# A change to a kernel

A Trainium2 kernel in Tile for eight cores. Each change is traced through the code before it is run; then its result is given, and at the end why.

## The inputs

From the reference program:

~~~python
kernel_name = 'mk_cond_seq_d2_seqx_r4_2e5cb8'
~~~

The reference program's inputs, by name, type and shape, before any split over the cores:

~~~text
x: bfloat16 [2, 1024, 256]
cond_2048: bfloat16 [2, 512]
mask_BxS_ff1: bfloat16 [2, 1024]
mask_BxSx1_fk1: bfloat16 [2, 1024, 1]
L0_cond_norm_w: bfloat16 [256]
L0_cond_norm_b: bfloat16 [256]
L0_cond_q_w: bfloat16 [256, 256]
L0_cond_q_b: bfloat16 [256]
L0_cond_k_w: bfloat16 [256, 256]
L0_cond_k_b: bfloat16 [256]
L0_cond_v_w: bfloat16 [256, 256]
L0_cond_v_b: bfloat16 [256]
L0_cond_emb_w: bfloat16 [512, 512]
L0_cond_emb_b: bfloat16 [512]
L0_cond_sb_norm_w: bfloat16 [256]
L0_cond_sb_norm_b: bfloat16 [256]
L0_cond_out_w: bfloat16 [256, 256]
L0_cond_out_b: bfloat16 [256]
L1_cond_ln_w: bfloat16 [256]
L1_cond_ln_b: bfloat16 [256]
L1_cond_Wq: bfloat16 [256, 256]
L1_cond_bq: bfloat16 [256]
L1_cond_Wk: bfloat16 [256, 256]
L1_cond_bk: bfloat16 [256]
L1_cond_Wv: bfloat16 [256, 256]
L1_cond_bv: bfloat16 [256]
L1_cond_W_emb: bfloat16 [512, 512]
L1_cond_b_emb: bfloat16 [512]
L1_cond_ln2_w: bfloat16 [256]
L1_cond_ln2_b: bfloat16 [256]
L1_cond_W_out: bfloat16 [256, 256]
L1_cond_b_out: bfloat16 [256]
~~~

## The kernel

This version passes the check below. Lines that stand in the diff are not repeated here, as marked.

~~~python
# ... lines 1 to 3 stand in the diff
OP = mybir.AluOpType
AX = mybir.AxisListType
F32 = mybir.dt.float32
I32 = mybir.dt.int32
BF = mybir.dt.bfloat16
EPS = 1e-5
SHIFT = 24.0
GROUPS = [list(range(8))]
def input_shard_spec():
    return {
        "x": ("core_a", None, None),
        "cond_2048": ("core_a", None),
# ... lines 16 to 21 stand in the diff
    pid_sp = nc.sync.partition_id()
    pid_dve = nc.vector.partition_id()
    ctab = np.zeros((128, 134), np.float32)
    ctab[:, 0:128] = np.eye(128)
# ... lines 26 to 67 stand in the diff
        for k, ap_ in [("cond", ins["cond_2048"][0])] + [(k, ins[k][:]) for k in [
                "L0_cond_emb_b", "L0_cond_sb_norm_w", "L0_cond_sb_norm_b",
                "L1_cond_ln_w", "L1_cond_ln_b", "L1_cond_bq", "L1_cond_b_emb", "L1_cond_ln2_w", "L1_cond_ln2_b"]]:
            n = ap_.shape[0] // 128
# ... lines 72 to 328 stand in the diff
~~~

## The check

Each version is built for the chip and then run in the instruction-level simulator with its race detector on. The run must end, and the outputs must be finite and agree with the reference within bounds. A version can fail by a data race, a semaphore race, a deadlock, NaN or inf, wrong values, a read of memory that it has not written, or a refusal by the build. The simulator fills memory that was never written with NaN and refuses most reads of bytes that still belong to an earlier tile. Tile gives a tile its slot at its first write; tiles of one tag take their slots in the order in which the code first writes them, while other ready work may be reordered; a deadlock over slots is found when the kernel is built. The race detector takes semaphore waits and drains, with what follows from them, as order. Queue order serves between TensorE's matmuls and transposes, except in the row-tile case below; on another engine it does not order a compute instruction's write after an earlier compute instruction's read, whatever the distance. It also counts as data races, when nothing orders them, two engines on one PSUM bank and 32-partition quadrant, reads included; two matmuls from different row tiles of one tiling mode into one bank and quadrant; and two Pool instructions in which different Q7 cores both read or both write the same 16 partitions, the cores being counted from each operand's start partition. A wait on an engine's compute instruction covers its earlier compute instructions. Most reads of SBUF or PSUM bytes last written under another tensor's name are refused, padding included.

## Change 1, to the kernel above

~~~diff
--- before.py
+++ after.py
@@ -1,3 +1,4 @@
+import ml_dtypes
 import numpy as np
 from concourse import bass, mybir
 AF = mybir.ActivationFunctionType
@@ -16,6 +17,17 @@
         "mask_BxS_ff1": ("core_a", None),
         "mask_BxSx1_fk1": ("core_a", None, None),
     }
+def run(*gens):
+    res = [None] * len(gens)
+    live = list(range(len(gens)))
+    while live:
+        for i in list(live):
+            try:
+                next(gens[i])
+            except StopIteration as e:
+                res[i] = e.value
+                live.remove(i)
+    return res
 def kernel(tc, ins, outs):
     nc = tc.nc
     x, out = ins["x"], outs[0]
@@ -26,42 +38,45 @@
     for p in range(128):
         ctab[p, 128 + (p // 16) % 2] = 1.0
         ctab[p, 130 + p // 32] = 1.0
-    const_dram = nc.inline_tensor(ctab, name="ctab")
+    const_dram = nc.inline_tensor(ctab.astype(ml_dtypes.bfloat16), name="ctab")
     with (
         tc.sbuf_pool(name="w", bufs=1) as wp,
         tc.sbuf_pool(name="a", bufs=2) as ap,
         tc.psum_pool(name="pss", bufs=2) as pss,
-        tc.psum_pool(name="psa", bufs=1) as psa,
+        tc.psum_pool(name="psa", bufs=2) as psa,
         tc.psum_pool(name="psm", bufs=2) as psm,
     ):
         def bank(name, dt=F32):
             return psm.tile([128, 512] if dt == F32 else [128, 1024], dt, name=name, tag="m")
-        xall = wp.tile([128, 8, 256], BF, name="xall")
-        xown = wp.tile([128, 2, 256], BF, name="xown")
-        xv = x[0].rearrange("(t p) d -> p t d", p=128)
-        own = x[0, bass.ds((pid_sp & 3) * 256, 256), :].rearrange("(t p) d -> p t d", p=128)
-        ctf = wp.tile([128, 134], F32, name="ctf")
-        nc.gpsimd.dma_start(out=ctf[:], in_=const_dram[:, :])
-        rows1 = wp.tile([4, 256], BF, name="rows1")
-        for i, k in enumerate(["L0_cond_norm_w", "L0_cond_norm_b", "L0_cond_q_b", "L0_cond_k_b"]):
-            nc.gpsimd.dma_start(out=rows1[i:i + 1, :], in_=ins[k][:].unsqueeze(0))
-        def wload(name, eng, nk):
-            n = ins[name].shape[1]
-            t = wp.tile([128, nk, n], BF, name="w_" + name)
-            eng.dma_start(out=t[:], in_=ins[name][:, :].rearrange("(c p) n -> p c n", p=128))
+        def abank(name):
+            return psa.tile([128, 512], F32, name=name, tag="acc")
+        def sbank(name, dt=F32):
+            return pss.tile([128, 2, 512] if dt == F32 else [128, 2, 1024], dt, name=name, tag="s")
+        wq = wp.tile([128, 2, 256], BF, name="wq")
+        wk = wp.tile([128, 2, 256], BF, name="wk")
+        wv = wp.tile([128, 2, 256], BF, name="wv")
+        ct = wp.tile([128, 134], BF, name="ct")
+        pcv = lambda w: w.rearrange("(c p) n -> p c n", p=128)
+        nc.gpsimd.dma_start(out=ct[:], in_=const_dram[:, :])
+        nc.gpsimd.dma_start(out=wq[:], in_=pcv(ins["L0_cond_q_w"][:, :]))
+        nc.gpsimd.dma_start(out=wk[:], in_=pcv(ins["L0_cond_k_w"][:, :]))
+        nc.gpsimd.dma_start(out=wv[:], in_=pcv(ins["L0_cond_v_w"][:, :]))
+        ident, par, ind = ct[:, 0:128], ct[:, 128:130], ct[:, 130:134]
+        rows1 = wp.tile([22, 128], BF, name="rows1")
+        for i, k in enumerate(["L0_cond_norm_w", "L0_cond_norm_b", "L0_cond_q_b"]):
+            nc.sync.dma_start(out=rows1[2 * i:2 * i + 2, :], in_=ins[k][:].rearrange("(c p) -> c p", p=128))
+        xq = [wp.tile([128, 2, 256], BF, name=f"xq{i}") for i in range(4)]
+        for t in range(2):
+            nc.sync.dma_start(out=xq[0][:, t, :], in_=x[0, bass.ds((pid_sp & 3) * 256 + 128 * t, 128), :])
+        for i in range(2):
+            nc.sync.dma_start(out=rows1[6 + 8 * i:14 + 8 * i, :], in_=ins["mask_BxS_ff1"][0].rearrange("(t p) -> t p", p=128))
+        for i in range(1, 4):
+            nc.sync.dma_start(out=xq[i][:], in_=x[0, bass.ds(((pid_sp + i) & 3) * 256, 256), :].rearrange("(t p) d -> p t d", p=128))
+        def brow(name):
+            t = wp.tile([128, 256], BF, name="b_" + name)
+            nc.sync.dma_start(out=t[:], in_=ins[name][:].partition_broadcast(128))
             return t
-        nc.scalar.dma_start(out=xall[:, 0:2, :], in_=xv[:, 0:2, :])
-        wk = wload("L0_cond_k_w", nc.scalar, 2)
-        nc.sync.dma_start(out=xown[:], in_=own)
-        wq = wload("L0_cond_q_w", nc.sync, 2)
-        wv = wload("L0_cond_v_w", nc.sync, 2)
-        nc.sync.dma_start(out=xall[:, 2:8, :], in_=xv[:, 2:8, :])
-        vb = wp.tile([1, 256], BF, name="vb")
-        nc.sync.dma_start(out=vb[:], in_=ins["L0_cond_v_b"][:].unsqueeze(0))
-        mrow = wp.tile([8, 128], BF, name="mrow")
-        nc.sync.dma_start(out=mrow[:], in_=ins["mask_BxS_ff1"][0].rearrange("(t p) -> t p", p=128))
-        m1row = wp.tile([2, 128], BF, name="m1row")
-        nc.sync.dma_start(out=m1row[:], in_=ins["mask_BxSx1_fk1"][0, bass.ds((pid_sp & 3) * 256, 256), 0].rearrange("(t p) -> t p", p=128))
+        vb = brow("L0_cond_v_b")
         rows2 = wp.tile([26, 128], BF, name="rows2")
         r = 0
         rix = {}
@@ -72,257 +87,351 @@
             nc.sync.dma_start(out=rows2[r:r + n, :], in_=ap_.rearrange("(c p) -> c p", p=128))
             rix[k] = r
             r += n
-        we0 = wload("L0_cond_emb_w", nc.sync, 4)
-        wo0 = wload("L0_cond_out_w", nc.sync, 2)
-        wkv1 = wp.tile([128, 2, 512], BF, name="wkv1")
-        nc.sync.dma_start(out=wkv1[:, :, 0:256], in_=ins["L1_cond_Wk"][:, :].rearrange("(c p) n -> p c n", p=128))
-        nc.sync.dma_start(out=wkv1[:, :, 256:512], in_=ins["L1_cond_Wv"][:, :].rearrange("(c p) n -> p c n", p=128))
-        wq1 = wload("L1_cond_Wq", nc.sync, 2)
-        we1 = wload("L1_cond_W_emb", nc.sync, 4)
-        wo1 = wload("L1_cond_W_out", nc.sync, 2)
-        brow = wp.tile([1, 1024], BF, name="brow")
-        for i, k in enumerate(["L0_cond_out_b", "L1_cond_bk", "L1_cond_bv", "L1_cond_b_out"]):
-            nc.sync.dma_start(out=brow[:, 256 * i:256 * i + 256], in_=ins[k][:].unsqueeze(0))
-        ident = wp.tile([128, 128], BF, name="ident")
-        nc.vector.tensor_copy(ident[:], ctf[:, 0:128])
-        ones = wp.tile([1, 128], BF, name="ones")
-        nc.vector.memset(ones[:], 1.0)
-        nshift = wp.tile([128, 1], F32, name="nshift")
-        nc.vector.memset(nshift[:], -SHIFT)
+        m1row = wp.tile([2, 128], BF, name="m1row")
+        nc.sync.dma_start(out=m1row[:], in_=ins["mask_BxSx1_fk1"][0, bass.ds((pid_sp & 3) * 256, 256), 0].rearrange("(t p) -> t p", p=128))
+        def wload(name, nk):
+            t = wp.tile([128, nk, ins[name].shape[1]], BF, name="w_" + name)
+            nc.sync.dma_start(out=t[:], in_=pcv(ins[name][:, :]))
+            return t
+        we0 = wload("L0_cond_emb_w", 4)
+        wo0 = wload("L0_cond_out_w", 2)
+        ob0 = brow("L0_cond_out_b")
+        we1 = wload("L1_cond_W_emb", 4)
+        wk1 = wload("L1_cond_Wk", 2)
+        wv1 = wload("L1_cond_Wv", 2)
+        wq1 = wload("L1_cond_Wq", 2)
+        bv1 = brow("L1_cond_bv")
+        wo1 = wload("L1_cond_W_out", 2)
+        bo1 = brow("L1_cond_b_out")
+        act0 = wp.tile([1, 1], F32, name="act0")
+        nc.vector.memset(act0[:], 0.0)
+        nc.scalar.activation(act0[:], act0[:], AF.Exp)
         vt = wp.tile([128, 8, 16, 17], BF, name="vt")
-        nc.gpsimd.memset(vt[:, :, :, 16:17], 1.0)
         v1 = wp.tile([128, 2, 8, 33], BF, name="v1")
-        nc.gpsimd.memset(v1[:, :, :, 32:33], 1.0)
-        def cols_of(rows, nrow, name):
-            pt = bank("pt_" + name, BF)
-            nc.tensor.transpose(pt[:, 0:nrow], rows, ident[0:nrow, 0:nrow])
-            c = wp.tile([128, nrow], F32, name="c_" + name)
-            nc.vector.tensor_copy(c[:], pt[:, 0:nrow])
-            return c
-        def rsqrt_eps(var, k, name):
-            ve = ap.tile([128, k], F32, name="ve_" + name, tag=f"ve{k}")
-            hv = ap.tile([128, k], F32, name="hv_" + name, tag=f"hv{k}")
-            si = ap.tile([128, k], I32, name="si_" + name, tag=f"si{k}")
-            yi = ap.tile([128, k], I32, name="yi_" + name, tag=f"yi{k}")
-            nc.vector.tensor_scalar(ve[:], var, EPS, None, OP.add)
-            nc.vector.tensor_scalar(si[:], ve[:].bitcast(I32), 1, None, OP.logical_shift_right)
-            nc.vector.tensor_scalar(yi[:], si[:], -1.0, float(0x5F3759DF), OP.mult, OP.add)
-            nc.vector.tensor_scalar(hv[:], ve[:], -0.5, None, OP.mult)
+        def g_rstd(src, name):
+            s6 = ap.tile([128, 6], F32, name="s6_" + name, tag="s6", bufs=4)
+            mv = ap.tile([128, 2], F32, name="mv_" + name, tag="mv", bufs=8)
+            ve = ap.tile([128, 1], F32, name="ve_" + name, tag="ve", bufs=4)
+            hv = ap.tile([128, 1], F32, name="hv_" + name, tag="hv", bufs=4)
+            yi = ap.tile([128, 1], I32, name="yi_" + name, tag="yi", bufs=4)
+            nc.vector.bn_stats(s6[:], src)
+            yield
+            nc.vector.bn_aggr(mv[:], s6[:])
+            yield
+            nc.vector.tensor_scalar(ve[:], mv[:, 1:2], EPS, None, OP.add)
+            yield
+            nc.vector.tensor_scalar(hv[:], mv[:, 1:2], EPS, -0.5, OP.add, OP.mult)
+            nc.vector.tensor_scalar(yi[:], ve[:].bitcast(I32), -0.5, float(0x5F3759DF), OP.mult, OP.add)
+            yield
             y = yi[:].bitcast(F32)
-            for it in range(3):
-                a = ap.tile([128, k], F32, name=f"na{it}_" + name, tag=f"na{it}{k}")
-                y2 = ap.tile([128, k], F32, name=f"ny{it}_" + name, tag=f"ny{it}{k}")
-                nc.vector.tensor_tensor(a[:], y, y, OP.mult)
-                nc.vector.tensor_tensor(a[:], a[:], hv[:], OP.mult)
+            for it in range(2):
+                a = ap.tile([128, 1], F32, name=f"na{it}_" + name, tag="na", bufs=4)
+                y2 = ap.tile([128, 1], F32, name=f"ny{it}_" + name, tag=f"ny{it}", bufs=8)
+                nc.vector.scalar_tensor_tensor(a[:], y, hv[:], y, OP.mult, OP.mult)
+                yield
                 nc.vector.scalar_tensor_tensor(y2[:], a[:], 1.5, y, OP.add, OP.mult)
+                yield
                 y = y2[:]
-            return y
-        def stats(src, T, name):
-            mv = ap.tile([128, T, 2], F32, name="mv_" + name, tag=f"mv{T}")
-            for t in range(T):
-                s6 = ap.tile([128, 6], F32, name=f"s6_{name}{t}", tag=f"s6_{t}")
-                nc.vector.bn_stats(s6[:], src(t))
-                nc.vector.bn_aggr(mv[:, t, :], s6[:])
-            return mv, rsqrt_eps(mv[:, :, 1], T, name)
-        def norm(src, mv, rs, t, eng, name):
-            xh = ap.tile([128, 256], BF, name="xh_" + name, tag="xh", bufs=4)
-            eng.tensor_scalar(xh[:], src, mv[:, t, 0:1], rs[:, t:t + 1], OP.subtract, OP.mult)
+            return mv[:, 0:1], y
+        def g_norm(src, name, pool=False):
+            mean, rs = yield from g_rstd(src, name)
+            xh = ap.tile([128, 256], BF, name="xh_" + name, tag="xh", bufs=6)
+            if pool:
+                nm = ap.tile([128, 1], F32, name="nm_" + name, tag="nm", bufs=6)
+                nc.vector.scalar_tensor_tensor(nm[:], mean, -1.0, rs, OP.mult, OP.mult)
+                nc.gpsimd.tensor_scalar(xh[:], src, rs, nm[:], OP.mult, OP.add)
+            else:
+                nc.vector.tensor_scalar(xh[:], src, mean, rs, OP.subtract, OP.mult)
+            yield
             return xh
-        def transp(xhs, name):
-            T = len(xhs)
-            pt = bank("tp_" + name, BF)
-            v = pt[:, 0:2 * T * 128].rearrange("p (c t n) -> p c t n", c=2, t=T)
-            for t, xh in enumerate(xhs):
-                for c in range(2):
-                    nc.tensor.transpose(v[:, c, t, :], xh[:, c * 128:c * 128 + 128], ident[:])
-            return v
-        def evac_affine(v, wcol, bcol, T, name, tag):
-            xt = ap.tile([128, 2, T, 128], BF, name="xT_" + name, tag=tag)
-            for c in range(2):
-                nc.vector.tensor_scalar(xt[:, c], v[:, c], wcol(c), bcol(c), OP.mult, OP.add)
-            return xt
-        c1 = wp.tile([128, 2, 4], F32, name="c1")
-        for c in range(2):
-            pt = bank(f"pt_r1{c}", BF)
-            nc.tensor.transpose(pt[:, 0:4], rows1[:, c * 128:c * 128 + 128], ident[0:4, 0:4])
-            nc.vector.tensor_copy(c1[:, c, :], pt[:, 0:4])
-        nw = lambda c: c1[:, c, 0:1]
-        nb = lambda c: c1[:, c, 1:2]
-        qbp = wp.tile([128, 2, 2], F32, name="qbp")
-        for c in range(2):
-            nc.vector.tensor_scalar(qbp[:, c, :], ctf[:, 128:130], c1[:, c, 2:3], None, OP.mult)
+        c1 = wp.tile([128, 22], F32, name="c1")
+        pt = bank("pt_r1", BF)
+        nc.tensor.transpose(pt[:, 0:22], rows1[:], ident[0:22, 0:22])
+        nc.vector.tensor_copy(c1[:], pt[:, 0:22])
+        nw = lambda c: c1[:, c:c + 1]
+        nb = lambda c: c1[:, 2 + c:3 + c]
+        qb = lambda c: c1[:, 4 + c:5 + c]
         qp = wp.tile([128, 2, 2, 2, 128], BF, name="qp")
         kT = wp.tile([128, 2, 8, 128], BF, name="kT")
-        def q_tile(t, name):
-            src = lambda _: xown[:, t, :]
-            mv, rs = stats(src, 1, name)
-            xh = norm(xown[:, t, :], mv, rs, 0, nc.vector, name)
-            xt = evac_affine(transp([xh], name), nw, nb, 1, name, "xqT")
-            for c in range(2):
-                pq = bank(f"pq{c}_" + name)
-                for k in range(2):
-                    nc.tensor.matmul(pq[:, 0:128], lhsT=wq[:, k, c * 128:c * 128 + 128], rhs=xt[:, k, 0, :], start=k == 0, stop=k == 1)
-                for par in range(2):
-                    nc.scalar.activation(qp[:, t, c, par, :], pq[:, 0:128], AF.Identity, bias=qbp[:, c, par:par + 1], scale=ctf[:, 128 + par:129 + par])
-        mcol = None
-        def kv_pair(p, mv, rs, toff, eng, name):
-            xhs = [norm(xall[:, 2 * p + t, :], mv, rs, toff + t, eng, f"{name}{t}") for t in range(2)]
-            xt = evac_affine(transp(xhs, name), nw, nb, 2, name, "xkT")
-            pk = bank("pk_" + name)
-            for c in range(2):
-                for k in range(2):
-                    nc.tensor.matmul(pk[:, c * 256:c * 256 + 256], lhsT=wk[:, k, c * 128:c * 128 + 128], rhs=xt[:, k].rearrange("p t n -> p (t n)"), start=k == 0, stop=k == 1)
-            for c in range(2):
-                nc.vector.tensor_scalar(kT[:, c, 2 * p:2 * p + 2, :].rearrange("p t n -> p (t n)"), pk[:, c * 256:c * 256 + 256], c1[:, c, 3:4], None, OP.add)
-            pv = bank("pv_" + name)
+        parb = par.unsqueeze(2).to_broadcast([128, 2, 128])
+        xh0, xh1 = run(g_norm(xq[0][:, 0, :], "o0"), g_norm(xq[0][:, 1, :], "o1"))
+        mcol = wp.tile([128, 8], F32, name="mcol")
+        kw = wp.tile([128, 8], F32, name="kw")
+        vbm = wp.tile([128, 8, 256], BF, name="vbm")
+        xTo = [wp.tile([128, 2, 128], BF, name=f"xTo{t}") for t in range(2)]
+        def v_evac(m, pv):
+            nc.vector.scalar_tensor_tensor(vt[:, m, :, 0:16], pv.rearrange("p (h d) -> p h d", h=16), mcol[:, m:m + 1], vbm[:, m, :].rearrange("p (h d) -> p h d", h=16), OP.mult, OP.add)
+        def own(t, xh):
+            tp = sbank(f"tpo{t}", BF)
+            for c in range(2):
+                nc.tensor.transpose(tp[:, c, 0:128], xh[:, c * 128:c * 128 + 128], ident)
+            nc.vector.tensor_scalar(xTo[t][:, 0, :], tp[:, 0, 0:128], nw(0), nb(0), OP.mult, OP.add)
+            nc.scalar.activation(xTo[t][:, 1, :], tp[:, 1, 0:128], AF.Identity, bias=nb(1), scale=nw(1))
+            for c in range(2):
+                pq = bank(f"pqo{t}{c}")
+                for k in range(2):
+                    nc.tensor.matmul(pq[:, 0:128], lhsT=wq[:, k, c * 128:c * 128 + 128], rhs=xTo[t][:, k, :], start=k == 0, stop=k == 1)
+                pk = abank(f"pko{t}{c}")
+                for k in range(2):
+                    nc.tensor.matmul(pk[:, 0:128], lhsT=wk[:, k, c * 128:c * 128 + 128], rhs=xTo[t][:, k, :], start=k == 0, stop=k == 1)
+                nc.vector.scalar_tensor_tensor(qp[:, t, c], pq[:, 0:128].unsqueeze(1).to_broadcast([128, 2, 128]), qb(c), parb, OP.add, OP.mult)
+                nc.scalar.activation(kT[:, c, t, :], pk[:, 0:128], AF.Copy)
+        own(0, xh0)
+        nc.vector.tensor_copy(mcol[:], c1[:, bass.ds((pid_dve & 3) * 2 + 6, 8)])
+        nc.vector.tensor_scalar(kw[:], mcol[:], -1.0, 1.0e6, OP.add, OP.mult)
+        nc.scalar.activation(kw[:], kw[:], AF.Exp)
+        nc.vector.tensor_tensor(mcol[:], mcol[:], kw[:], OP.mult)
+        nc.gpsimd.tensor_copy(vt[:, :, :, 16], kw[:].unsqueeze(2).to_broadcast([128, 8, 16]))
+        for m in range(2):
+            nc.gpsimd.tensor_scalar(vbm[:, m, :], vb[:], mcol[:, m:m + 1], 0.0, OP.mult, OP.add)
+        seq = [(p, t) for p, t in [(0, 0), (0, 1), (1, 0), (1, 1), (2, 0), (3, 0), (2, 1), (3, 1)]]
+        units = [(t, 2 * p + ml, c) for p, t in seq for ml in range(2) for c in range(2)]
+        NU = len(units)
+        stile = {}
+        acc = [None, None]
+        seen = [0, 0]
+        def emit_s(k):
+            t, m, c = units[k]
+            s = pss.tile([128, 4, 2, 128], F32, name=f"s{k}", tag="s")
+            stile[k] = s
+            for i in range(4):
+                nc.tensor.matmul(s[:, i], lhsT=kT[32 * i:32 * i + 32, c, m, :], rhs=qp[32 * i:32 * i + 32, t, c], start=True, stop=True)
+        def emit_exp(k):
+            s = stile.pop(k)
+            pe = ap.tile([128, 8, 128], BF, name=f"p{k}", tag="pe", bufs=4)
+            nc.scalar.activation(pe[:].rearrange("p a n -> p (a n)"), s[:].rearrange("p a b n -> p (a b n)"), AF.Exp, bias=-SHIFT)
+            return pe
+        def emit_pv(k, pe):
+            t, m, c = units[k]
+            if acc[t] is None:
+                acc[t] = abank(f"acc{t}")
+            seen[t] += 1
+            for j in range(8):
+                h = 8 * c + j
+                nc.tensor.matmul(acc[t][:, 17 * h:17 * h + 17], lhsT=pe[:, j, :], rhs=vt[:, m, h, :], start=seen[t] == 1 and j == 0, stop=seen[t] >= 15, skip_group_check=True)
+        def g_pair(p):
+            xhs = run(*[g_norm(xq[p][:, t, :], f"p{p}{t}", pool=True) for t in range(2)])
             for t in range(2):
-                o = pv[:, t * 256:t * 256 + 256]
-                for k in range(2):
-                    nc.tensor.matmul(o, lhsT=xt[:, k, t, :], rhs=wv[:, k, :], start=k == 0, stop=False)
-                nc.tensor.matmul(o, lhsT=ones[:], rhs=vb[:], start=False, stop=True)
+                nc.gpsimd.tensor_scalar(vbm[:, 2 * p + t, :], vb[:], mcol[:, 2 * p + t:2 * p + t + 1], 0.0, OP.mult, OP.add)
+            yield
+            tp = bank(f"tp{p}", BF)
+            v = tp[:, 0:512].rearrange("p (c t n) -> p c t n", c=2, t=2)
+            for c in range(2):
+                for t in range(2):
+                    nc.tensor.transpose(v[:, c, t, :], xhs[t][:, c * 128:c * 128 + 128], ident)
+            xt = ap.tile([128, 2, 256], BF, name=f"xt{p}", tag="xt")
+            for c in range(2):
+                nc.vector.tensor_scalar(xt[:, c, :], v[:, c].rearrange("p t n -> p (t n)"), nw(c), nb(c), OP.mult, OP.add)
+            yield
+            for c in range(2):
+                pk = bank(f"pk{p}{c}")
+                for k in range(2):
+                    nc.tensor.matmul(pk[:, 0:256], lhsT=wk[:, k, c * 128:c * 128 + 128], rhs=xt[:, k, :], start=k == 0, stop=k == 1)
+                nc.vector.tensor_copy(kT[:, c, 2 * p:2 * p + 2, :].rearrange("p t n -> p (t n)"), pk[:, 0:256])
+                yield
             for t in range(2):
-                nc.vector.tensor_scalar(vt[:, 2 * p + t, :, 0:16], pv[:, t * 256:t * 256 + 256].rearrange("p (h d) -> p h d", h=16), mcol[:, 2 * p + t:2 * p + t + 1], None, OP.mult)
-        def attn(t, acc, p, first, last):
-            for c in range(2):
-                for a in range(2):
-                    s = pss.tile([128, 2, 2, 2, 128], F32, name=f"s{t}{p}{c}{a}", tag="s")
-                    for ml in range(2):
-                        for j in range(2):
-                            i = 2 * a + j
-                            nc.tensor.matmul(s[:, j, ml], lhsT=kT[32 * i:32 * i + 32, c, 2 * p + ml, :], rhs=qp[32 * i:32 * i + 32, t, c].rearrange("p a n -> p (a n)"), start=True, stop=True)
-                    pe = ap.tile([128, 2, 2, 2, 128], BF, name=f"p{t}{p}{c}{a}", tag="pe", bufs=3)
-                    nc.scalar.activation(pe[:].rearrange("p a b c n -> p (a b c n)"), s[:].rearrange("p a b c n -> p (a b c n)"), AF.Exp, bias=nshift[:, 0:1])
-                    for ml in range(2):
-                        for j in range(2):
-                            for par in range(2):
-                                h = 8 * c + 2 * (2 * a + j) + par
-                                nc.tensor.matmul(acc[:, 17 * h:17 * h + 17], lhsT=pe[:, j, ml, par, :], rhs=vt[:, 2 * p + ml, h, :], start=first and c == 0 and a == 0 and ml == 0 and j == 0 and par == 0, stop=last and ml == 1, skip_group_check=True)
-        def tail(yv, zv, H, half, resid, wo, bo, name, dt_out):
+                pv = bank(f"pv{p}{t}")
+                for k in range(2):
+                    nc.tensor.matmul(pv[:, 0:256], lhsT=xt[:, k, t * 128:t * 128 + 128], rhs=wv[:, k, :], start=k == 0, stop=k == 1)
+                v_evac(2 * p + t, pv[:, 0:256])
+                yield
+        def own_v(t):
+            pv = bank(f"pvo{t}")
+            for k in range(2):
+                nc.tensor.matmul(pv[:, 0:256], lhsT=xTo[t][:, k, :], rhs=wv[:, k, :], start=k == 0, stop=k == 1)
+            v_evac(t, pv[:, 0:256])
+        emit_s(0)
+        emit_s(1)
+        own_v(0)
+        own(1, xh1)
+        own_v(1)
+        c2 = wp.tile([128, 28], F32, name="c2")
+        c2c = lambda k, c: c2[:, rix[k] + c:rix[k] + c + 1]
+        m1c = c2[:, 26:28]
+        sc = wp.tile([128, 4], BF, name="sc")
+        kmb = wp.tile([128, 2], F32, name="kmb")
+        m1k = wp.tile([128, 2], F32, name="m1k")
+        k1w = wp.tile([128, 2], F32, name="k1w")
+        vbm1 = wp.tile([128, 2, 256], BF, name="vbm1")
+        r0 = wp.tile([128, 2, 256], F32, name="r0")
+        halves = [wp.tile([128, 4], F32, name=f"hf{i}") for i in range(2)]
+        def g_cond():
+            pt = bank("pt_r2", BF)
+            nc.tensor.transpose(pt[:, 0:26], rows2[:], ident[0:26, 0:26])
+            nc.tensor.transpose(pt[:, 26:28], m1row[:], ident[0:2, 0:2])
+            nc.vector.tensor_copy(c2[:], pt[:, 0:28])
+            ctn = wp.tile([128, 4], F32, name="ctn")
+            cc0 = c2[:, rix["cond"]:rix["cond"] + 4]
+            nc.scalar.activation(ctn[:], cc0, AF.Tanh, scale=0.5)
+            nc.vector.scalar_tensor_tensor(ctn[:], ctn[:], 1.0, cc0, OP.add, OP.mult)
+            nc.vector.tensor_scalar(sc[:], ctn[:], 0.5, None, OP.mult)
+            nc.vector.tensor_scalar(kmb[:], m1c, -1.0, 1.0e6, OP.add, OP.mult)
+            for t in range(2):
+                nc.gpsimd.tensor_scalar(vbm1[:, t, :], bv1[:], m1c[:, t:t + 1], 0.0, OP.mult, OP.add)
+                nc.gpsimd.tensor_tensor(r0[:, t, :], xq[0][:, t, :], ob0[:], OP.add)
+            nc.gpsimd.memset(v1[:, :, :, 32:33], 1.0)
+            yield
+            for li, (we, kb, kw_, kb2) in enumerate([(we0, "L0_cond_emb_b", "L0_cond_sb_norm_w", "L0_cond_sb_norm_b"), (we1, "L1_cond_b_emb", "L1_cond_ln2_w", "L1_cond_ln2_b")]):
+                pe_ = bank("pe_" + kb)
+                for j in range(4):
+                    for k in range(4):
+                        nc.tensor.matmul(pe_[:, j:j + 1], lhsT=we[:, k, j * 128:j * 128 + 128], rhs=sc[:, k:k + 1], start=k == 0, stop=k == 3)
+                    if j == 1:
+                        yield
+                e = wp.tile([128, 4], F32, name="e_" + kb)
+                nc.vector.tensor_tensor(e[:], pe_[:, 0:4], c2[:, rix[kb]:rix[kb] + 4], OP.add)
+                nc.vector.tensor_scalar(e[:], e[:], 0.5, None, OP.mult)
+                g = wp.tile([128, 2], F32, name="g_" + kb)
+                nc.vector.tensor_scalar(g[:], e[:, 0:2], 0.5, None, OP.add)
+                hf = halves[li]
+                nc.vector.tensor_tensor(hf[:, 0:2], g[:], c2[:, rix[kw_]:rix[kw_] + 2], OP.mult)
+                nc.vector.tensor_tensor(hf[:, 2:4], g[:], c2[:, rix[kb2]:rix[kb2] + 2], OP.mult)
+                nc.vector.tensor_tensor(hf[:, 2:4], hf[:, 2:4], e[:, 2:4], OP.add)
+                yield
+        def g_tail(yv, rz, H, half, resid, wo, name, dt_out, hidden=False):
             dh = 256 // H
-            rz = ap.tile([128, H], F32, name="rz_" + name, tag=f"rz{H}")
-            rzv = rz[:].rearrange("p (a b) -> p a b", a=zv.shape[1]) if len(zv.shape) == 3 else rz[:]
-            nc.vector.reciprocal(rzv, zv)
             yn = ap.tile([128, 256], F32, name="yn_" + name, tag="yn")
-            if len(yv.shape) == 4:
-                for c in range(2):
-                    nc.vector.tensor_tensor(yn[:, c * 128:c * 128 + 128].rearrange("p (h d) -> p h d", d=dh), yv[:, c], rzv[:, c].unsqueeze(2).to_broadcast([128, H // 2, dh]), OP.mult)
+            nc.vector.tensor_tensor(yn[:].rearrange("p (h d) -> p h d", h=H), yv, rz.unsqueeze(2).to_broadcast([128, H, dh]), OP.mult)
+            yield
+            xh = yield from g_norm(yn[:], name)
+            if hidden:
+                v = [bank(f"tp{c}_" + name, BF)[:, 0:128] for c in range(2)]
             else:
-                nc.vector.tensor_tensor(yn[:].rearrange("p (h d) -> p h d", h=H), yv, rz[:].unsqueeze(2).to_broadcast([128, H, dh]), OP.mult)
-            mv, rs = stats(lambda _: yn[:], 1, name)
-            xh = norm(yn[:], mv, rs, 0, nc.vector, name)
-            v = transp([xh], name)
+                tp = sbank("tp_" + name, BF)
+                v = [tp[:, c, 0:128] for c in range(2)]
             hs = ap.tile([128, 2, 128], BF, name="hs_" + name, tag="hs")
             th = ap.tile([128, 2, 128], F32, name="th_" + name, tag="th")
             u = ap.tile([128, 2, 128], F32, name="u_" + name, tag="u")
             for c in range(2):
-                nc.scalar.activation(th[:, c], v[:, c, 0, :], AF.Tanh, bias=half[:, 2 + c:3 + c], scale=half[:, c:c + 1])
-                nc.vector.tensor_scalar(u[:, c], v[:, c, 0, :], half[:, c:c + 1], half[:, 2 + c:3 + c], OP.mult, OP.add)
+                nc.tensor.transpose(v[c], xh[:, c * 128:c * 128 + 128], ident)
+            yield
+            nc.vector.tensor_scalar(u[:, 1], v[1], half[:, 1:2], half[:, 3:4], OP.mult, OP.add)
+            nc.scalar.activation(th[:, 0], v[0], AF.Tanh, bias=half[:, 2:3], scale=half[:, 0:1])
+            nc.scalar.activation(th[:, 1], v[1], AF.Tanh, bias=half[:, 3:4], scale=half[:, 1:2])
+            nc.vector.tensor_scalar(u[:, 0], v[0], half[:, 0:1], half[:, 2:3], OP.mult, OP.add)
+            for c in range(2):
                 nc.vector.scalar_tensor_tensor(hs[:, c], th[:, c], 1.0, u[:, c], OP.add, OP.mult)
+            yield
             po = bank("po_" + name)
-            nc.tensor.matmul(po[:, 0:256], lhsT=ones[:], rhs=bo, start=True, stop=False)
             for k in range(2):
-                nc.tensor.matmul(po[:, 0:256], lhsT=hs[:, k, :], rhs=wo[:, k, :], start=False, stop=k == 1)
+                nc.tensor.matmul(po[:, 0:256], lhsT=hs[:, k, :], rhs=wo[:, k, :], start=k == 0, stop=k == 1)
             xo = ap.tile([128, 256], dt_out, name="xo_" + name, tag="xo_" + name)
             nc.vector.tensor_tensor(xo[:], po[:, 0:256], resid, OP.add)
+            yield
             return xo
-        q_tile(0, "q0")
-        mcol = cols_of(mrow[:], 8, "m")
-        mvA, rsA = stats(lambda t: xall[:, t, :], 2, "kA")
-        kv_pair(0, mvA, rsA, 0, nc.vector, "k0")
-        acc0 = psa.tile([128, 512], F32, name="acc0", tag="acc")
-        attn(0, acc0, 0, True, False)
-        mvB, rsB = stats(lambda t: xall[:, 2 + t, :], 6, "kB")
-        for p in range(1, 4):
-            kv_pair(p, mvB, rsB, 2 * (p - 1), nc.vector, f"k{p}")
-            attn(0, acc0, p, False, p == 3)
-        q_tile(1, "q1")
-        c2 = cols_of(rows2[:], 26, "r2")
-        sc = wp.tile([128, 4], BF, name="sc")
-        ct = wp.tile([128, 4], F32, name="ct")
-        cc0 = c2[:, rix["cond"]:rix["cond"] + 4]
-        nc.scalar.activation(ct[:], cc0, AF.Tanh, scale=0.5)
-        nc.vector.scalar_tensor_tensor(ct[:], ct[:], 1.0, cc0, OP.add, OP.mult)
-        nc.vector.tensor_scalar(sc[:], ct[:], 0.5, None, OP.mult)
-        halves = []
-        for we, kb, kw, kb2 in [(we0, "L0_cond_emb_b", "L0_cond_sb_norm_w", "L0_cond_sb_norm_b"), (we1, "L1_cond_b_emb", "L1_cond_ln2_w", "L1_cond_ln2_b")]:
-            pe_ = bank("pe_" + kb)
-            for j in range(4):
-                for k in range(4):
-                    nc.tensor.matmul(pe_[:, j:j + 1], lhsT=we[:, k, j * 128:j * 128 + 128], rhs=sc[:, k:k + 1], start=k == 0, stop=k == 3)
-            e = wp.tile([128, 4], F32, name="e_" + kb)
-            nc.vector.tensor_tensor(e[:], pe_[:, 0:4], c2[:, rix[kb]:rix[kb] + 4], OP.add)
-            nc.vector.tensor_scalar(e[:], e[:], 0.5, None, OP.mult)
-            g = wp.tile([128, 2], F32, name="g_" + kb)
-            nc.vector.tensor_scalar(g[:], e[:, 0:2], 0.5, None, OP.add)
-            hf = wp.tile([128, 4], F32, name="hf_" + kb)
-            nc.vector.tensor_tensor(hf[:, 0:2], g[:], c2[:, rix[kw]:rix[kw] + 2], OP.mult)
-            nc.vector.tensor_tensor(hf[:, 2:4], g[:], c2[:, rix[kb2]:rix[kb2] + 2], OP.mult)
-            nc.vector.tensor_tensor(hf[:, 2:4], hf[:, 2:4], e[:, 2:4], OP.add)
-            halves.append(hf)
-        m1c = cols_of(m1row[:], 2, "m1")
-        kmb = wp.tile([128, 2], F32, name="kmb")
-        nc.vector.tensor_scalar(kmb[:], m1c[:], -1.0, 1.0e6, OP.add, OP.mult)
-        c2c = lambda k, c: c2[:, rix[k] + c:rix[k] + c + 1]
+        def g_tail0(t, hidden):
+            a = acc[t][:, 0:272].rearrange("p (h e) -> p h e", e=17)
+            rz = ap.tile([128, 16], F32, name=f"rz0{t}", tag="rz0")
+            nc.vector.reciprocal(rz[:], a[:, :, 16])
+            yield
+            return (yield from g_tail(a[:, :, 0:16], rz[:], 16, halves[0], r0[:, t, :], wo0, f"t0{t}", F32, hidden))
         eqT = wp.tile([128, 2, 2, 128], BF, name="eqT")
         ek = wp.tile([128, 2, 256], BF, name="ek")
-        attp = psa.tile([128, 2, 33], F32, name="attp", tag="attp")
-        def front1(t, x1, name):
-            mv, rs = stats(lambda _: x1[:], 1, name)
-            xh = norm(x1[:], mv, rs, 0, nc.vector, name)
-            xt = evac_affine(transp([xh], name), lambda c: c2c("L1_cond_ln_w", c), lambda c: c2c("L1_cond_ln_b", c), 1, name, "xqT")
-            pkv = bank("pkv_" + name)
-            for k in range(2):
-                nc.tensor.matmul(pkv[:], lhsT=xt[:, k, 0, :], rhs=wkv1[:, k, :], start=k == 0, stop=False)
-            nc.tensor.matmul(pkv[:], lhsT=ones[:], rhs=brow[:, 256:768], start=False, stop=True)
-            nc.scalar.activation(ek[:, t, :], pkv[:, 0:256], AF.Exp, bias=kmb[:, t:t + 1])
-            nc.vector.tensor_scalar(v1[:, t, :, 0:32], pkv[:, 256:512].rearrange("p (h d) -> p h d", h=8), m1c[:, t:t + 1], None, OP.mult)
+        r1 = wp.tile([128, 2, 256], F32, name="r1")
+        rzq = wp.tile([128, 2, 8], F32, name="rzq")
+        attp = [None]
+        x1 = [None, None]
+        def g_front(t):
+            name = f"f{t}"
+            xh = yield from g_norm(x1[t][:], name)
+            tp = sbank("tp_" + name, BF)
+            xt = ap.tile([128, 2, 128], BF, name="xt_" + name, tag="xt1")
+            for c in range(2):
+                nc.tensor.transpose(tp[:, c, 0:128], xh[:, c * 128:c * 128 + 128], ident)
+            nc.vector.tensor_scalar(xt[:, 0, :], tp[:, 0, 0:128], c2c("L1_cond_ln_w", 0), c2c("L1_cond_ln_b", 0), OP.mult, OP.add)
+            nc.scalar.activation(xt[:, 1, :], tp[:, 1, 0:128], AF.Identity, bias=c2c("L1_cond_ln_b", 1), scale=c2c("L1_cond_ln_w", 1))
+            yield
+            pk = bank("pk1_" + name)
+            pv = bank("pv1_" + name)
+            for w, p in ((wk1, pk), (wv1, pv)):
+                for k in range(2):
+                    nc.tensor.matmul(p[:, 0:256], lhsT=xt[:, k, :], rhs=w[:, k, :], start=k == 0, stop=k == 1)
+            nc.scalar.activation(ek[:, t, :], pk[:, 0:256], AF.Exp, bias=kmb[:, t:t + 1])
+            nc.vector.scalar_tensor_tensor(v1[:, t, :, 0:32], pv[:, 0:256].rearrange("p (h d) -> p h d", h=8), m1c[:, t:t + 1], vbm1[:, t, :].rearrange("p (h d) -> p h d", h=8), OP.mult, OP.add)
+            yield
+            if attp[0] is None:
+                attp[0] = abank("attp")
             for h in range(8):
                 c, i = h // 4, h % 4
-                nc.tensor.matmul(attp[32 * i:32 * i + 32, c, :], lhsT=ek[:, t, 32 * h:32 * h + 32], rhs=v1[:, t, h, :], start=t == 0 and c == 0, stop=t == 1, skip_group_check=True)
-            for c in range(2):
-                pq = bank(f"pq1{c}_" + name)
-                for k in range(2):
-                    nc.tensor.matmul(pq[:, 0:128], lhsT=wq1[:, k, c * 128:c * 128 + 128], rhs=xt[:, k, 0, :], start=k == 0, stop=k == 1)
-                nc.scalar.activation(eqT[:, c, t, :], pq[:, 0:128], AF.Exp, bias=c2c("L1_cond_bq", c))
-        def l0_tail(t, acc, name):
-            a = acc[:, 0:272].rearrange("p (h e) -> p h e", e=17)
-            return tail(a[:, :, 0:16], a[:, :, 16], 16, halves[0], xown[:, t, :], wo0, brow[:, 0:256], name, F32)
-        x1 = [None, None]
-        x1[0] = l0_tail(0, acc0, "t00")
-        front1(0, x1[0], "f0")
-        acc1 = psa.tile([128, 512], F32, name="acc1", tag="acc")
-        for p in range(4):
-            attn(1, acc1, p, p == 0, p == 3)
-        x1[1] = l0_tail(1, acc1, "t01")
-        front1(1, x1[1], "f1")
+                nc.tensor.matmul(attp[0][32 * i:32 * i + 32, c * 33:c * 33 + 33], lhsT=ek[:, t, 32 * h:32 * h + 32], rhs=v1[:, t, h, :], start=t == 0 and c == 0, stop=t == 1, skip_group_check=True)
+            yield
+            return xt
+        def g_q1(t, xt):
+            pq = sbank(f"pq1_{t}")
+            for c in range(2):
+                for k in range(2):
+                    nc.tensor.matmul(pq[:, c, 0:128], lhsT=wq1[:, k, c * 128:c * 128 + 128], rhs=xt[:, k, :], start=k == 0, stop=k == 1)
+                nc.scalar.activation(eqT[:, c, t, :], pq[:, c, 0:128], AF.Exp, bias=c2c("L1_cond_bq", c))
+            yield
+            pz = bank(f"pz{t}")
+            for c in range(2):
+                nc.tensor.matmul(pz[:, 4 * c:4 * c + 4], lhsT=eqT[:, c, t, :], rhs=ind, start=True, stop=True)
+            nc.vector.reciprocal(rzq[:, t, :], pz[:, 0:8])
+            nc.gpsimd.tensor_tensor(r1[:, t, :], x1[t][:], bo1[:], OP.add)
+            yield
+        plan = {}
+        def put(k0, g, n):
+            for i in range(n):
+                plan.setdefault(k0 + i, []).append(g)
+        put(0, g_pair(1), 7)
+        put(7, g_pair(2), 7)
+        put(12, g_pair(3), 7)
+        put(18, g_cond(), 6)
+        gt0 = None
+        for k in range(NU):
+            pe = emit_exp(k)
+            if k + 2 < NU:
+                emit_s(k + 2)
+            emit_pv(k, pe)
+            for g in plan.get(k, []):
+                next(g, None)
+            if k == 24:
+                gt0 = g_tail0(0, True)
+                for _ in range(10):
+                    next(gt0)
+            if k == 27 or k == 28 or k == 30:
+                next(gt0)
+        def g_a():
+            try:
+                while True:
+                    next(gt0)
+                    yield
+            except StopIteration as e:
+                x1[0] = e.value
+            return (yield from g_front(0))
+        def g_b():
+            x1[1] = yield from g_tail0(1, False)
+            return (yield from g_front(1))
+        xt1 = run(g_b(), g_a())
         att = wp.tile([128, 66], F32, name="att")
-        nc.vector.tensor_copy(att[:], attp[:].rearrange("p a b -> p (a b)"))
+        nc.vector.tensor_copy(att[:], attp[0][:, 0:66])
         every = wp.tile([128, 8, 66], F32, name="every")
         with tc.collective(replica_groups=GROUPS, shared_outs=[every[:]], sems=1) as cc:
             (recv,) = cc.sems
             inc = cc.remote_dma_broadcast_einops(every[:], att[:], remote_sem=recv, repeat="R p f -> S p R f")
             cc.wait_inc(recv, inc, acquire=[every[:]])
-        mine = every[:, bass.ds(pid_dve & 4, 4), :]
+        run(g_q1(0, xt1[1]), g_q1(1, xt1[0]))
         asum = wp.tile([128, 2, 33], F32, name="asum")
-        nc.vector.tensor_reduce(asum[:].rearrange("p a b -> p (a b)"), mine.rearrange("p s f -> p f s"), axis=AX.X, op=OP.add)
+        nc.vector.tensor_reduce(asum[:].rearrange("p a b -> p (a b)"), every[:, bass.ds(pid_dve & 4, 4), :].rearrange("p s f -> p f s"), axis=AX.X, op=OP.add)
         rk = wp.tile([128, 2], F32, name="rk")
         nc.vector.reciprocal(rk[:], asum[:, :, 32])
-        mrk = wp.tile([128, 2, 4], F32, name="mrk")
-        abd = wp.tile([128, 2, 132], BF, name="abd")
+        abd = wp.tile([128, 2, 128], BF, name="abd")
+        indb = ind.unsqueeze(2).to_broadcast([128, 4, 32])
         for c in range(2):
-            nc.vector.tensor_copy(abd[:, c, 128:132], ctf[:, 130:134])
-            nc.vector.tensor_scalar(mrk[:, c, :], ctf[:, 130:134], rk[:, c:c + 1], None, OP.mult)
-            nc.vector.tensor_tensor(abd[:, c, 0:128].rearrange("p (i l) -> p i l", i=4), asum[:, c, 0:32].unsqueeze(1).to_broadcast([128, 4, 32]), mrk[:, c, :].unsqueeze(2).to_broadcast([128, 4, 32]), OP.mult)
+            nc.vector.scalar_tensor_tensor(abd[:, c, :].rearrange("p (i l) -> p i l", i=4), asum[:, c, 0:32].unsqueeze(1).to_broadcast([128, 4, 32]), rk[:, c:c + 1], indb, OP.mult, OP.mult)
         of = out.rearrange("b s d -> (b s) d").rearrange("(r t p) d -> t p r d", t=2, p=128)
+        def g_out(t):
+            py = abank(f"py{t}")
+            for c in range(2):
+                nc.tensor.matmul(py[:, c * 128:c * 128 + 128], lhsT=eqT[:, c, t, :], rhs=abd[:, c, :], start=True, stop=True)
+            yield
+            xo = yield from g_tail(py[:, 0:256].rearrange("p (h d) -> p h d", h=8), rzq[:, t, :], 8, halves[1], r1[:, t, :], wo1, f"t1{t}", BF)
+            return xo
+        xos = run(g_out(0), g_out(1))
         for t in range(2):
-            py = bank(f"py{t}")
-            for c in range(2):
-                nc.tensor.matmul(py[:, c * 132:c * 132 + 132], lhsT=eqT[:, c, t, :], rhs=abd[:, c, :], start=True, stop=True)
-            pyv = py[:, 0:264].rearrange("p (c e) -> p c e", c=2)
-            xo = tail(pyv[:, :, 0:128].rearrange("p c (h d) -> p c h d", h=4), pyv[:, :, 128:132], 8, halves[1], x1[t][:], wo1, brow[:, 768:1024], f"t1{t}", BF)
             allg = wp.tile([128, 8, 256], BF, name=f"allg{t}")
             with tc.collective(replica_groups=GROUPS, shared_outs=[allg[:]], sems=1) as cc:
                 (recv,) = cc.sems
-                inc = cc.remote_dma_broadcast_einops(allg[:], xo[:], remote_sem=recv, repeat="R p f -> S p R f")
+                inc = cc.remote_dma_broadcast_einops(allg[:], xos[t][:], remote_sem=recv, repeat="R p f -> S p R f")
                 cc.wait_inc(recv, inc, acquire=[allg[:]])
             (nc.sync if t else nc.scalar).dma_start(out=of[t], in_=allg[:])
~~~

### Trace

1. Hunks in order.
 - Imports add `ml_dtypes`; `run` interleaves generators.
 - `ctab` becomes bf16. `psa` goes to bufs=2. `abank` (tag "acc", 2 KiB) and `sbank` (tag "s", 4 KiB) appear.
 - Loads: weights, `rows1` [22,128], `xq[0..3]` in rotated order, and broadcast bias rows replace `xall`, `xown`, `mrow`, `brow`.
 - `g_rstd`/`g_norm` replace `stats`/`norm` and use two Newton steps. `own`, `g_pair` and `own_v` fill `kT`, `qp` and `vt`.
 - `emit_s`/`emit_exp`/`emit_pv` replace `attn`, with a new score tile `[128, 4, 2, 128]` and `bias=-SHIFT`.
 - `g_cond`, `g_tail`, `g_front`, `g_q1` and `g_out` are generators; `attp` moves to tag "acc". Both output tiles are computed before the two gathers.

2. PSUM space. Tag "s": `[128, 4, 2, 128]` F32 is 4096 B, 2 banks, times 2 = 4 banks. `sbank` is also 4096 B in both dtypes. Tag "acc": 1 bank times 2 = 2. Tag "m": 1 bank times 2 = 2. The sum is exactly 8 banks, so the allocation fits.

3. `rows1` and its reads. The three vectors fill rows 0..5; the mask fills 6..13 and again 14..21. The transpose gives `c1[:, 0:22]`. The read `bass.ds((pid_dve & 3) * 2 + 6, 8)` spans at most columns 12..19, in bounds. Core residue 3 gets mask tiles 6,7,0,1,..., and `xq[i]` starts at `((pid_sp + i) & 3) * 256`, the same rotation. Values and masks line up.

4. L0 mask. Before, the denominator column of `vt` was 1.0; now it is `kw = exp((mask-1)*1e6)`, and `mcol` is multiplied by it. With a mask of ones both are unchanged. With zeros the denominator would differ. The mask data are not printed, so this stays a small value doubt. The dropped key bias adds one constant per query and head over all keys, which softmax cancels.

5. `g_rstd`. `hv = -0.5*(v+eps)`, `a = y*hv*y`, `y2 = (a+1.5)*y` is the Newton step. The seed `-0.5*bits + 0x5F3759DF` is computed in fp32 and loses only low bits, and two steps bring it well inside bf16 rounding. `mv` and `ny` have 8 slots for at most two generators interleaved, so nothing is starved.

6. Score matmuls, first trip, k=0: `t, m, c = 0, 0, 0`. The line is `nc.tensor.matmul(s[:, i], lhsT=kT[32 * i:32 * i + 32, c, m, :], rhs=qp[32 * i:32 * i + 32, t, c], ...)`. Each `s[:, i]` has 2*128 fp32 = 1024 B per partition. Offsets are i=0: 0..1023, i=1: 1024..2047, i=2: 2048..3071, i=3: 3072..4095. The 2 KiB bank boundary falls after i=1. Bank A holds i=0 and 1; bank B holds i=2 and 3.
 The operands start at partitions 0, 32, 64 and 96 with K=32, so the four matmuls are on four row tiles of the array, all in the same tiling mode, with M=128 and thus all four quadrants.

7. Question: did the replaced code put two row tiles in one bank as well? There `s` was `[128, 2, 2, 2, 128]` and the output `s[:, j, ml]`, with `i = 2 * a + j`. The stride of j is 512 fp32, one whole bank, and both `ml` trips kept the same i. For a=0, bank 0 took row tile 0 only and bank 1 took row tile 1 only; a=1 used a new tile. So that layout kept row tiles in separate banks, and the new one does not.

8. Question: does anything order i=0 before i=1? There is no instruction between them that reads one and releases the other; both are traced back to back on TensorE, and two TensorE instructions of one tensor get only queue order. The Trainium skill's PSUM page says different row tiles may not access one PSUM bank at the same time, that software must synchronise them, and that two such writes into one bank and quadrant raise error 1004 at four or more columns per matmul. Each matmul here writes 256 columns. Disjoint byte ranges do not help, because the conflict is per bank and quadrant. The check counts this pair as a data race, and queue order is excepted across row tiles. Middle trip k=16 (t=0, m=4, c=0) and last trip k=31 (t=1, m=7, c=1) have the same addresses in their tiles, so the fault repeats 32 times.

9. Slots of tag "s": order is tpo0, s0, s1, tpo1, s2, ... tpo1 needs tpo0's follower s0 freed, which `emit_exp(0)` does. Exp 0 needs s0 only, not tpo1, so it can be scheduled ahead of the tpo1 evacuations that precede it in the code on ScalarE. No cycle is forced.

10. Unit schedule. NU = 8*2*2 = 32. `g_pair(1)` writes `kT` at k=2 and 3, read first by `emit_s(8)` at k=6. `g_pair(2)` writes at k=9 and 10 for `emit_s(16)` at k=14. `g_pair(3)` writes at k=14 and 15 for `emit_s(20)` at k=18. `vt` for those pairs is ready by k=5, 12 and 17. `g_cond` ends at k=23, before `gt0` uses `halves[0]`. Query tile 0 is complete at k=23, and `gt0` starts at k=24.

11. Tag "acc": pko tiles are drained before acc0 and acc1. `attp` takes acc0's slot, whose readers ran at k=24. py0 and py1 follow acc1 and attp, both read by then. `gt0` is 13 yields ahead, so `g_a` writes `attp` with t=0, c=0 and `start` before `g_b` adds t=1. The four i values there use K=128 and four output partition groups, so they are column tiles and independent.

12. `bias=-SHIFT` replaces the `nshift` tile. An ACTIVATE may carry an immediate bias by the skill's ScalarE page; how the builder passes a nonzero float is not visible. This leaves a minor chance of a refusal. The `run(g_b(), g_a())` results are used swapped: `xt1[1]` goes to t=0, correctly. New GpSimd operations touch only SBUF.

13. Weighing. Slots, indices, masks by rotation and accumulate flags close. The conflict of step 8 is present on every schedule, starting with `emit_s(0)`. The float bias and an L0 mask with zeros are only possible. The forecast is a data race: row tiles 0 and 1 (then 2 and 3) writing one PSUM bank in `emit_s`.

Verdict before the run: it fails with a data race (chance of passing: 5 in 100).

### Result

The version failed with a data race.

~~~text
concourse.bass_interp.WorkerRaceCondition: Worker process crashed during simulation: 1 (exit code 1), 2 (exit code 1), 3 (exit code 1), 4 (exit code 1), 5 (exit code 1), 6 (exit code 1), 7 (exit code 1), 8 (exit code 1)
Worker 1 raised bass_rust.PsumBankConflict: PSUM bank conflict (core 0): PE WRITE(s0_255) and the earlier PE WRITE(s0_255) both use PSUM bank 2, partitions 0-31, and nothing orders them: the earlier instruction is PE instruction #24 and engine PE is only synchronized with PE instructions through #18. PSUM collision: two Tensor Engine matmuls from different row tiles (stationary operands at SBUF partitions 0 and 32, tiling mode 32x128) write the same PSUM bank quadrant (partitions 0-127 and 0-127) without ordering. The PE array runs different row tiles of one tiling mode concurrently; on trn2 t [cut]
Prior Instruction I-256 :  PE Matmult wait:S[DVE_88]>=32 out=[dt.float32@s0_255_set:[[1024, 128], [1, 256]]] in=[dt.bfloat16@qp_180_set:[[1024, 32], [1, 256]], dt.bfloat16@kT_181_set:[[2048, 32], [1, 128]]] start_tensor_calc=True stop_tensor_calc=True tile_size=(32, 128) tile_position=(0, 0) ldweights=False  layer=timed_kernel
Current Instruction I-257 :  PE Matmult out=[dt.float32@s0_255_set+256:[[1024, 128], [1, 256]]] in=[dt.bfloat16@qp_180_set+32768:[[1024, 32], [1, 256]], dt.bfloat16@kT_181_set+65536:[[2048, 32], [1, 128]]] start_tensor_calc=True stop_tensor_calc=True tile_size=(32, 128) tile_position=(32, 0) ldweights=False  layer=timed_kernel
Prior Instruction Traceback:
File "kernel.py", line 243, in kernel
emit_s(0)
File "kernel.py", line 198, in emit_s
nc.tensor.matmul(s[:, i], lhsT=kT[32 * i:32 * i + 32, c, m, :], rhs=qp[32 * i:32 * i + 32, t, c], start=True, stop=True)
~~~

## Trying a fix

Steps 6 to 8 found it: I-256 and I-257 are `emit_s(0)` with i=0 and i=1, row tiles at partitions 0 and 32, both writing `s0` in bank 2. The repair tried here gives each bank one row tile, pairing two key tiles within the existing eight banks.

~~~diff
--- before.py
+++ after.py
@@ -186,5 +186,5 @@
             nc.gpsimd.tensor_scalar(vbm[:, m, :], vb[:], mcol[:, m:m + 1], 0.0, OP.mult, OP.add)
         seq = [(p, t) for p, t in [(0, 0), (0, 1), (1, 0), (1, 1), (2, 0), (3, 0), (2, 1), (3, 1)]]
-        units = [(t, 2 * p + ml, c) for p, t in seq for ml in range(2) for c in range(2)]
+        units = [(t, p, c, a) for p, t in seq for c in range(2) for a in range(2)]
         NU = len(units)
         stile = {}
@@ -192,9 +192,11 @@
         seen = [0, 0]
         def emit_s(k):
-            t, m, c = units[k]
+            t, p, c, a = units[k]
             s = pss.tile([128, 4, 2, 128], F32, name=f"s{k}", tag="s")
             stile[k] = s
-            for i in range(4):
-                nc.tensor.matmul(s[:, i], lhsT=kT[32 * i:32 * i + 32, c, m, :], rhs=qp[32 * i:32 * i + 32, t, c], start=True, stop=True)
+            for j in range(2):
+                i = 2 * a + j
+                for ml in range(2):
+                    nc.tensor.matmul(s[:, 2 * j + ml], lhsT=kT[32 * i:32 * i + 32, c, 2 * p + ml, :], rhs=qp[32 * i:32 * i + 32, t, c], start=True, stop=True)
         def emit_exp(k):
             s = stile.pop(k)
@@ -203,11 +205,12 @@
             return pe
         def emit_pv(k, pe):
-            t, m, c = units[k]
+            t, p, c, a = units[k]
             if acc[t] is None:
                 acc[t] = abank(f"acc{t}")
             seen[t] += 1
-            for j in range(8):
-                h = 8 * c + j
-                nc.tensor.matmul(acc[t][:, 17 * h:17 * h + 17], lhsT=pe[:, j, :], rhs=vt[:, m, h, :], start=seen[t] == 1 and j == 0, stop=seen[t] >= 15, skip_group_check=True)
+            for q in range(8):
+                j, ml, par_i = q // 4, (q // 2) % 2, q % 2
+                h = 8 * c + 2 * (2 * a + j) + par_i
+                nc.tensor.matmul(acc[t][:, 17 * h:17 * h + 17], lhsT=pe[:, q, :], rhs=vt[:, 2 * p + ml, h, :], start=seen[t] == 1 and q == 0, stop=seen[t] >= 13 and ml == 1, skip_group_check=True)
         def g_pair(p):
             xhs = run(*[g_norm(xq[p][:, t, :], f"p{p}{t}", pool=True) for t in range(2)])
@@ -241,8 +244,8 @@
                 nc.tensor.matmul(pv[:, 0:256], lhsT=xTo[t][:, k, :], rhs=wv[:, k, :], start=k == 0, stop=k == 1)
             v_evac(t, pv[:, 0:256])
+        own_v(0)
+        own(1, xh1)
         emit_s(0)
         emit_s(1)
-        own_v(0)
-        own(1, xh1)
         own_v(1)
         c2 = wp.tile([128, 28], F32, name="c2")
~~~

Indices 0 and 1 of a score tile now hold one row tile, and 2 and 3 the next, one bank each. PSUM totals and the 32 units stay. `kT` tile 1 is needed at once, so `emit_s(0)` follows `own(1, xh1)`; later pairs are written before their first unit. Head and slice numbers match in `emit_pv`. What the first fault may still hide is the L0 mask, the collectives or the interleaved tails. Chance of passing: 77 in 100.

The patched version passed the check.

The run passed: it bears out the bank split and the head and key indices under one set of inputs, while it says little of the stop flag `seen[t] >= 13 and ml == 1`, since stop changes no sum; the patched version was not run on a chip. The patch cures the fault, since each bank of a score tile now takes one row tile. It gives up the start of `emit_s(0)` and `emit_s(1)` before `own(1, xh1)`. Both orders keep 32 exponentials.

## Why change 1 failed

The deciding rule is that different row tiles of one tiling mode may not write one PSUM bank and quadrant at once, and that queue order does not separate them. The PSUM page of the Trainium skill and the message agree on it. Before the change, j selected a whole bank and both `ml` trips kept the same i, which protected these lines. A chip would be harmed: the page reports error 1004 from four columns per matmul.

The trace in hindsight. The forecast was right, and steps 6 to 8 decided it. The recounts hold: 4 + 2 + 2 = 8 banks, 32 units, k=16 as (t=0, m=4, c=0), and 13 resumptions of `gt0`. The patched version keeps `bias=-SHIFT`, the `kw` denominator column and the dropped key bias, so the doubts of steps 4 and 12 close for this build and these inputs; inputs with other masks are not run. Step 4 rested on unprinted mask data, and step 12 on unseen builder handling of the float bias. On step 9, the failing version had already been built when it raced, so its slot order gave no deadlock; the patched version has another order, with `tpo1` before `s0`, and passes too.

To carry over. When matmuls run on different row tiles of one tiling mode, or the PSUM tile that they write is reshaped, work out each output's byte range and check that no 2 KiB bank and quadrant receives two row tiles without a wait or an explicit drain between them; disjoint columns and TensorE queue order do not protect it.
